# A change to a kernel

A Trainium2 kernel in raw Bass. Each change is traced through the code before it is run; then its result is given, and at the end why.

## The inputs

From the reference program:

~~~python
kernel_name = 'mk_conv_attn_hybrid_d2_conv_nhwc128_r4_65f8a1'
~~~

The reference program's inputs, by name, type and shape:

~~~text
x: float32 [8, 16, 16, 32]
L0_conv_w_in: float32 [32, 32]
L0_conv_b_in: float32 [32]
L0_conv_dw_w: float32 [3, 3, 1, 32]
L0_conv_dw_b: float32 [32]
L0_conv_ln_g: float32 [32]
L0_conv_ln_b: float32 [32]
L0_conv_w_off: float32 [32, 144]
L0_conv_b_off: float32 [144]
L0_conv_w_msk: float32 [32, 72]
L0_conv_b_msk: float32 [72]
L0_conv_w_out: float32 [32, 32]
L0_conv_b_out: float32 [32]
L1_ffn_router_w: float32 [32, 8]
L1_ffn_router_b: float32 [8]
L1_ffn_expert_w: float32 [8, 32, 32]
L1_ffn_expert_b: float32 [8, 32]
~~~

## The kernel

This version passes the check below. Parts that the changes do not touch are left out, as marked.

~~~python
from contextlib import ExitStack
import concourse.bass as bass
from concourse import mybir
F32 = mybir.dt.float32
I32 = mybir.dt.int32
ALU = mybir.AluOpType
ACT = mybir.ActivationFunctionType
AX = mybir.AxisListType.X
NI, H, W, C = 8, 16, 16, 32
P = NI * H
G, GC = 8, 4
K = 3
NP = K * K
NOFF, NMSK = 2 * NP * G, NP * G
NPROJ = NOFF + NMSK
PAD = 2 * NI
D = K
TW = 2 * K - 1
NX = 4
CHUNKS = tuple((x0, NX) for x0 in range(0, W, NX))
NCH = len(CHUNKS)
NJ = W * G
SLOTS = 3
PADY = K - 1
HP = H + 2 * PADY
VECTOR_PAIRS = ((0, 0), (1, 0), (0, 1), (0, 2), (1, 1), (1, 2))
POOL_PAIRS = ((2, 0), (2, 1), (2, 2))
PAIRS_OF_ROW = (((0, 0),), ((1, 0), (0, 1)), ((0, 2), (2, 0), (1, 1)), ((2, 1), (1, 2)), ((2, 2),))
PIECES = (((0, 2), (2, 5)), ((0, 5),), ((0, 5),), ((0, 5),), ((0, 2), (2, 4), (4, 5)))
HALVES = 2
GA = 2
GI = NI // GA
GT = GI * HALVES
NT = NI * HALVES
NE = 8
GN_EPS, CONV_EPS, LN_EPS = 1e-5, 1e-6, 1e-5
SCORE_BOUND = float(C)
LOG_EXP = "natural_log_exp_and_others"
OUT_OF_RACE = -1e30
WARM = {"start": 5, "group sums": 5, "squares": 4, "normalised": 1, "hats": 22, "layer norm": 5,
        "projection weights": 1}
def bcast(ap, dim, n):
    shape = list(ap.shape)
    return ap.unsqueeze(dim).to_broadcast(shape[:dim] + [n] + shape[dim:])
def hybrid_block(nc, a, out):
    with ExitStack() as ctx:
        def sb(name, shape, dt=F32):
            return ctx.enter_context(nc.sbuf_tensor(name, shape, dt))
        def sem(name):
            return ctx.enter_context(nc.semaphore(name))
# ... lines 51 to 64 left out
        ident = wide_ident[:, PAD:PAD + P]
        same_channel = sb("same_channel", [P, C])
        chan_mean = sb("chan_mean", [P, 4, C])
        quad_mask = sb("quad_mask", [P, 4])
        tile_mask = sb("tile_mask", [GT * NE, GT])
        ones = sb("ones", [P, P])
        neg_bound = sb("neg_bound", [P, 1])
# ... lines 72 to 134 left out
        tok = sb("tok", [P, NT, C])
        tok_s = sb("tok_s", [P, NT])
        tok_c = sb("tok_c", [P, NT, C])
        tok_q = sb("tok_q", [P, NT, C])
        tok_v = sb("tok_v", [P, NT])
        tok_d = sb("tok_d", [P, NT])
        tok_r = sb("tok_r", [P, NT])
        lnT = sb("lnT", [P, GA, HALVES, P])
        x_ctok = sb("x_ctok", [P, NT, C])
        w_mean = sb("w_mean", [P, 4])
        w_out_c = sb("w_out_c", [P, 4, C])
        same_quad = sb("same_quad", [P, 4, C])
        probs = image_all[:, 0:H // 2, :].rearrange("p y j -> p (y j)").rearrange(
            "p (n h s) -> p n h s", n=NI, h=HALVES)
        att_d = sb("att_d", [P, NT])
        att_r = sb("att_r", [P, NT])
        late = prod[:, :, :, :, :].rearrange("p a b k j -> p (a b k j)")
        def late_part(i):
            return late[:, i * NT * C:(i + 1) * NT * C]
        sqT = late_part(1).rearrange("p (a t) -> p a t", a=GA)
        rT = late_part(7).rearrange("p (a t) -> p a t", a=GA)
        tok2 = late_part(0).rearrange("p (t c) -> p t c", c=C)
        attT = late_part(5).rearrange("p (a t) -> p a t", a=GA)
        att = late_part(6).rearrange("p (t c) -> p t c", c=C)
        ln2T = late_part(2).rearrange("p (a h t) -> p a h t", a=GA, h=HALVES)
        logit = sb("logit", [P, NT, NE])
        lsame = sb("lsame", [P, NT, NE])
# ... lines 162 to 172 left out
        ps = ctx.enter_context(nc.psum_tensor("ps", [P, 8, 512], F32))
        image_dram = nc.dram_tensor("image_dram", [P, W * C], F32).ap()
# ... lines 175 to 184 left out
            sem(n) for n in ("xT_done", "vec_T", "ln_T", "x_mean", "x_var", "conv_done", "x_proj_done", "conv_T",
                             "proj_done", "coef_done", "image_T", "flag_sum", "taps_used", "samp_T", "conv_out",
                             "tokT_done", "varT_done", "ln_back", "scores_done", "pv_done", "att_done", "ln2T_done", "logits_done", "gateT_done",
                             "experts_done", "residual_done", "bias_done"))
        (tap_cols_ready, vec_cols_ready, ln_cols_ready, gn_rstd_ready, conv_squared, conv_rstd_ready, x_proj_ready, lower_ready, gT_ready, probs_ready, abs_ready,
         my_ready, over_ready, sampT_ready, sqT_ready, rT_ready, exp_done, attT_ready, ln2T_ready,
         tok2_squared, tok2_rstd_ready, gap_exp, gateT_ready, act_gated, result_ready) = (
            sem(n) for n in ("tap_cols_ready", "vec_cols_ready", "ln_cols_ready", "gn_rstd_ready", "conv_squared", "conv_rstd_ready", "x_proj_ready", "lower_ready",
                             "gT_ready", "probs_ready", "abs_ready", "my_ready", "over_ready", "sampT_ready",
                             "sqT_ready", "rT_ready", "exp_done", "attT_ready", "ln2T_ready",
                             "tok2_squared", "tok2_rstd_ready", "gap_exp", "gateT_ready", "act_gated", "result_ready"))
        (centring_ready, chan_mean_ready, x_summed, x_segments, x_normed, conv_summed, conv_normed,
         logits_read, upper_ready, last_hats, first_my, rden_ready, vector_weighted, image_ready, flag_ready, taps_ready, far_done, w_out_c_ready, samp_ready, sampT_copied, tok_ready, tok_centred, lnT_ready, att_ready,
         tok2_centred, tok2_summed, logits_kept, gap_ready, chosen, rtotal_ready, gate_s_ready, gated_ready, vector_summed, last_result_ready) = (
            sem(n) for n in ("centring_ready", "chan_mean_ready", "x_summed", "x_segments", "x_normed",
                             "conv_summed", "conv_normed", "logits_read", "upper_ready", "last_hats", "first_my", "rden_ready", "vector_weighted", "image_ready",
                             "flag_ready", "taps_ready", "far_done", "w_out_c_ready", "samp_ready", "sampT_copied", "tok_ready", "tok_centred",
                             "lnT_ready", "att_ready", "tok2_centred", "tok2_summed", "logits_kept", "gap_ready",
                             "chosen", "rtotal_ready", "gate_s_ready", "gated_ready", "vector_summed", "last_result_ready"))
        block = ctx.enter_context(nc.Block())
        def pbank(b, n=512, at=0):
            return ps[:, b, at:at + n]
        proj_ps = ps[:, :, :].rearrange("p b (t j) -> p (b t) j", t=2)
        CHUNK_SLOT = (12, 8, 4, 0)
        ACT_LOWER = (2, 3)
        COEF = (0, 2)
        MY = (4, 5)
        SAMPLED, SPARE = 6, 7
        SAMP_T = (7, 1, 2, 3)
        TOK_T, VAR_T = (5, 0), (4, 1)
        CONV_OUT, PV = 2, 6
        SCORE = (4, 5, 6, 7, 0, 1, 2, 3)
        LN_BACK = 4
        EXPERT = (5, 3, 4, 1, 0, 3, 4, 2)
        EXPERT_ORDER = (0, 1, 2, 3, 4, 7, 5, 6)
        GATE_T = 5
        ACT_GATED = (3, 7)
        VECTOR_GATED = (0, 1, 2, 4, 5, 6)
        POOL_SUMS = ((0, 0, 2), (1, 0, 2))
        def pixels_of(ty):
            lo, hi = max(0, K - 1 - ty), min(H, H + K - 1 - ty)
            return lo, hi
        def columns_of(ch):
            x0, nx = CHUNKS[ch]
            return slice(x0 * G, (x0 + nx) * G)
        def offsets_of(ch):
            slot = CHUNK_SLOT[ch]
            return proj_ps[:, slot:slot + NX, 0:NOFF].rearrange("p x (s g) -> p x s g", g=G)
        def hats_of(ch, d):
            return hat[:, :, d, columns_of(ch)].rearrange("p s (x g) -> p x s g", g=G)
        def my_bank(i):
            return pbank(MY[i % 2], K * NJ).rearrange("p (k j) -> p k j", k=K)
        def y_weights(engine, ky, dy, dst):
            return engine.tensor_tensor(dst, prob[:, ky:NP:K, :], hat[:, NP + ky:2 * NP:K, dy, :], ALU.mult)
        def x_weights(engine, ky, dy, rows):
            return engine.tensor_tensor(prod[:, ky, dy].rearrange("p (k d) j -> p k d j", d=D), bcast(rows, 2, D),
                                        hat[:, ky:NP:K, :, :], ALU.mult)
        def coef_rows(ty, t0, t1):
            b = COEF[ty % len(COEF)]
            return ps[:, b:b + 2, :].rearrange("p b j -> p (b j)")[:, t0 * P:t1 * P]
        def pieces_ready(ty, piece):
            return sum(len(p) for p in PIECES[:ty]) + piece + 1
        sampled = pbank(SAMPLED, GC * NJ).rearrange("p (c j) -> p j c", c=GC)
        def tokens_of(t, ga, side):
            return t.rearrange("n y (b s h) c -> s (y b) n (h c)", s=2, h=HALVES)[side, :, ga * GI:(ga + 1) * GI, :]
        def on_chip(buf, ga, side):
            return buf[64 * side:64 * side + 64, ga, :, :, :].rearrange("p n h c -> p n (h c)")
        def gated_by_channel(ga, q0, q1):
            return gated[:, ga, q0:q1, :, :, :].rearrange("p q h e c -> p (q h) (e c)").rearrange("p t (c e) -> p t c e", e=NE)
        @block.sync
        def _(sp):
# ... lines 256 to 275 left out
            sp.dma_start(router_b_all[:, :], a["router_b"].unsqueeze(0).to_broadcast([P, NE])).then_inc(late_in, 16)
            sp.wait_ge(image_ready, 1)
            for tx in (0, 1, 3, 4):
                lo, hi = max(0, G * (K - 1 - tx)), min(P, P + G * (K - 1 - tx))
                shift = G * (tx - (K - 1))
                sp.dma_start(images[lo:hi, tx, :, :, :], images[lo + shift:hi + shift, K - 1, :, :, :]).then_inc(img_in, 16)
            sp.wait_ge(flag_ready, 1)
            far = sp.value_load(flag[0:1, 0:1], min_val=0, max_val=1)
            with sp.If(far > 0):
# ... lines 285 to 295 left out
            sp.dma_start(tokens_of(out, 1, 0), on_chip(result, 1, 0)).then_inc(stored, 16)
            sp.wait_ge(stored, GA * 2 * 16)
        @block.gpsimd
        def _(g):
            count = [0]
            def then(ins):
                count[0] += 1
                ins.then_inc(pool_step, 1)
                g.wait_ge(pool_step, count[0])
            def where(view, pattern, base, mult, op, fill):
                return g.affine_select(out=view, in_=view, compare_op=op, fill=fill, base=base,
                                       pattern=pattern, channel_multiplier=mult)
# ... lines 308 to 342 left out
            ins.then_inc(proj_w_ready, 1)
            g.memset(images[:, K - 1, :, 0:PADY, :], 0.0)
            then(g.memset(images[:, K - 1, :, PADY + H:HP, :], 0.0))
            then(g.memset(images[0:32, 0:2, :, :, :], 0.0))
            then(g.memset(images[96:128, 3:5, :, :, :], 0.0))
            for ty in range(K - 1):
                ins = g.memset(taps[:, ty, :, :, 0:NI * pixels_of(ty)[0]], 0.0)
            ins.then_inc(edges_ready, 1)
            g.wait_ge(edges_ready, 1)
            g.wait_ge(tok_in, 5 * 16)
            xt = x_tok[:, :, :, :, :].rearrange("p a n h c -> p (a n h) c")
            g.tensor_tensor(xt, xt, bcast(b_out_all[:, :], 1, NT), ALU.add).then_inc(x_tok_ready, 1)
            g.tensor_scalar(same_quad[:, :, :], bcast(quad_mask[:, :], 2, C), 1.0, None, ALU.mult).then_inc(late_ready, 1)
            g.wait_ge(late_in, 8 * 16)
            g.tensor_tensor(w_out_bd[:, :, :], bcast(w_out4[:, :], 1, 4), bcast(quad_mask[:, :], 2, C),
                            ALU.mult).then_inc(late_ready, 1)
            g.tensor_tensor(router_bd[:, :, :], bcast(router4[:, :], 1, 4), bcast(quad_mask[:, :], 2, NE),
                            ALU.mult).then_inc(late_ready, 1)
            then(g.memset(tile_mask[:, :], 1.0))
            then(where(tile_mask[:, :], [[-NE, GT]], 0, 1, ALU.is_ge, 0.0))
            then(where(tile_mask[:, :], [[NE, GT]], NE - 1, -1, ALU.is_ge, 0.0))
            g.tensor_tensor(expert_b_bd[:, :, :], bcast(expert_b8[:, :], 1, GT),
                            bcast(tile_mask[:, :], 2, C), ALU.mult).then_inc(late_ready, 1)
            g.iota(priority[:, :], [[-1, NE]], base=NE, channel_multiplier=0,
                   allow_small_or_imprecise_dtypes=True)
# ... lines 368 to 373 left out
            g.iota(pixel_no[:, :], [[1, W]], base=0, channel_multiplier=0,
                   allow_small_or_imprecise_dtypes=True).then_inc(late_ready, 1)
            for ch in range(NCH - 1):
                j = columns_of(ch)
                g.wait_ge(abs_ready, ch + 1)
                g.tensor_scalar(hat[:, :, 1, j], absoff[:, :, j], -1.0, 1.0, ALU.mult, ALU.add).then_inc(middle_ready, 1)
                if ch not in ACT_LOWER:
                    g.wait_ge(upper_ready, ch + 1)
                    g.tensor_tensor(hat[:, :, 0, j], absoff[:, :, j], hat[:, :, 2, j], ALU.subtract).then_inc(pool_lower_ready, 1)
            g.wait_ge(probs_ready, NCH)
            g.wait_ge(lower_ready, len(ACT_LOWER))
            g.wait_ge(pool_lower_ready, NCH - len(ACT_LOWER))
            g.wait_ge(upper_ready, NCH)
            def rows_for_vector(*numbers):
                for i in numbers:
                    y_weights(g, *VECTOR_PAIRS[i], my[:, VECTOR_PAIRS[i][0], VECTOR_PAIRS[i][1]]).then_inc(my_made, 1)
            def own_pair(i):
                ky, dy = POOL_PAIRS[i]
                then(y_weights(g, ky, dy, my[:, ky, dy]))
                x_weights(g, ky, dy, my[:, ky, dy]).then_inc(pool_weighted, 1)
            g.wait_ge(first_my, 1)
            rows_for_vector(1)
            g.wait_ge(last_hats, 1)
            g.wait_ge(middle_ready, NCH - 1)
            rows_for_vector(2, 3, 4)
# ... lines 399 to 416 left out
            for ga in range(GA):
                t = slice(ga * GT, (ga + 1) * GT)
                g.wait_ge(tok_centred, ga + 1)
                g.tensor_scalar(tok[:, t, :], tok[:, t, :], -1.0, None, ALU.add).then_inc(tok_less_ready, 1)
            for ga in range(GA):
                t = slice(ga * GT, (ga + 1) * GT)
                g.wait_ge(att_ready, ga + 1)
                g.wait_ge(tok_less_ready, ga + 1)
                g.tensor_tensor(tok2[:, t, :], att[:, t, :], tok[:, t, :], ALU.add).then_inc(tok2_ready, 1)
            g.wait_ge(rtotal_ready, 1)
            g.wait_ge(chosen, 1)
# ... lines 428 to 436 left out
        def _(pe):
            def keep_warm(bank, n):
                for _ in range(n):
                    pe.matmul(pbank(bank, P), ident, ident, start=True, stop=True)
# ... lines 441 to 450 left out
            def over_segments(at, even, odd):
                mean = chan_mean[:, :, :].rearrange("p q c -> p (q c)")
                pe.matmul(pbank(0, NI, at), mean, even, start=True, stop=False)
                return pe.matmul(pbank(0, NI, at), mean, odd, start=False, stop=True)
# ... lines 455 to 504 left out
            def add_weights(ty):
                if ty >= len(COEF):
                    pe.wait_ge(taps_ready, pieces_ready(ty - len(COEF), len(PIECES[ty - len(COEF)]) - 1))
                first = [True, True]
                for ky, dy in PAIRS_OF_ROW[ty]:
                    if (ky, dy) in VECTOR_PAIRS:
                        pe.wait_ge(vector_weighted, VECTOR_PAIRS.index((ky, dy)) + 1)
                    else:
                        pe.wait_ge(pool_weighted, POOL_PAIRS.index((ky, dy)) + 1)
# ... lines 514 to 521 left out
            def add_taps(ty):
                for piece, (t0, t1) in enumerate(PIECES[ty]):
                    pe.wait_ge(taps_ready, pieces_ready(ty, piece))
                    for tx in range(t0, t1):
                        for c in range(GC):
                            last = NI * pixels_of(ty)[1]
                            ins = pe.matmul(ps[0:last, SAMPLED, c * NJ:(c + 1) * NJ], taps[:, ty % SLOTS, tx, c, 0:last], ident,
                                            start=(ty == 0 and tx == 0 and c == 0),
                                            stop=(ty == TW - 1 and tx == TW - 1), is_transpose=True,
                                            skip_group_check=True)
                ins.then_inc(taps_used, 1)
            pe.wait_ge(upper_ready, 1)
            pe.wait_ge(abs_ready, 1)
            for c in range(GC):
# ... lines 536 to 543 left out
            pe.wait_ge(x_proj_ready, 1)
            pe.matmul(ps[0:1, SPARE, 0:1], over_all[:, :], ones[:, 0:1], start=True, stop=True).then_inc(flag_sum, 1)
            add_taps(1)
            add_weights(3)
# ... lines 548 to 551 left out
            def centred_input(ga):
                for h in range(HALVES):
                    i = ga * GT + h * GI
                    pe.matmul(pbank(TOK_T[ga], P, h * P), x_ctok[:, i:i + GI, :], ident,
                              start=(h == 0), stop=False, skip_group_check=True)
            def tokens_channels_first(ga):
                for h in range(HALVES):
                    for side in range(2):
                        for q in range(GI):
                            ins = pe.matmul(pbank(TOK_T[ga], 64, h * P + side * 64)[q * C:(q + 1) * C, :],
                                            w_out_c[:, 2 * side + h, :], sampT[:, ga * GI + q, :, :], start=False,
                                            stop=(h == HALVES - 1 and side == 1), skip_group_check=True)
                ins.then_inc(tokT_done, 1)
            def variance(ga):
                pe.wait_ge(late_ready, 1)
                pe.wait_ge(sqT_ready, ga + 1)
                pe.matmul(pbank(VAR_T[ga], HALVES * P), same_quad[:, :, :], sqT[:, ga, :], start=True, stop=True).then_inc(varT_done, 1)
            pe.wait_ge(x_proj_ready, 1)
            pe.wait_ge(x_ctok_ready, GA)
            centred_input(0)
            for b in range(4):
                pe.wait_ge(samp_ready, b + 1)
                pe.transpose(pbank(SAMP_T[b], P), samp[:, b * 4 * G:(b + 1) * 4 * G, :].rearrange("p j c -> p (j c)"),
                             ident).then_inc(samp_T, 1)
            centred_input(1)
            pe.wait_ge(w_out_c_ready, 1)
            pe.wait_ge(sampT_ready, 2)
            pe.wait_ge(sampT_copied, 2)
            tokens_channels_first(0)
            tokens_channels_first(1)
            variance(0)
            variance(1)
            def tokens_first(ga):
                for side in range(2):
                    out_ps = ps[64 * side:64 * side + 64, CONV_OUT + ga, 0:GT * C].rearrange("p (h n c) -> p h n c", h=HALVES, n=GI)
                    for n in range(GI):
                        ins = pe.matmul(out_ps[:, :, n, :], sampT[:, ga * GI + n, :, :],
                                        w_out_bd[:, 2 * side:2 * side + 2, :], start=True, stop=True)
                ins.then_inc(conv_out, 1)
            def channels_first(bank, src, ga):
                for h in range(HALVES):
                    i = ga * GT + h * GI
                    t = pe.transpose(pbank(bank, P, h * P), src[:, i:i + GI, :], ident)
                return t
            def scores(ga):
                pe.wait_ge(lnT_ready, ga + 1)
                for q in range(GI):
                    if SCORE[ga * GI + q] >= CONV_OUT and ga == 1:
                        pe.wait_ge(tok_ready, SCORE[ga * GI + q] - CONV_OUT + 1)
                    for h in range(HALVES):
                        ins = pe.matmul(pbank(SCORE[ga * GI + q], 2 * P, h * 2 * P), lnT[q * C:(q + 1) * C, ga, h, :],
                                        lnT[q * C:(q + 1) * C, ga, :, :], start=True, stop=True)
                    if q % 2 == 1:
                        ins.then_inc(scores_done, 1)
            def values_back():
                pe.wait_ge(exp_done, 1)
                for ga in range(GA):
                    for h in range(HALVES):
                        ins = pe.transpose(pbank(LN_BACK, P, (ga * HALVES + h) * P), lnT[:, ga, h, :], ident)
                ins.then_inc(ln_back, 1)
            def weighted(ga):
                pe.wait_ge(exp_done, 2 + ga)
                pe.wait_ge(values_ready, ga + 1)
                for h in range(HALVES):
                    for q in range(GI):
                        ins = pe.matmul(ps[q * C:(q + 1) * C, PV + ga, 0:HALVES * P], tok_q[:, ga * GT + h * GI + q, :],
                                        probs[:, ga * GI + q, h, :], start=(h == 0), stop=(h == HALVES - 1))
                ins.then_inc(pv_done, 1)
            def att_to_tokens(ga):
                pe.wait_ge(attT_ready, ga + 1)
                for h in range(HALVES):
                    ins = pe.transpose(pbank(PV + ga, P, (HALVES + h) * P), attT[:, ga, h * P:(h + 1) * P], ident)
                ins.then_inc(att_done, 1)
            def router(ga):
                pe.wait_ge(ln2T_ready, ga + 1)
                for h in range(HALVES):
                    ins = pe.matmul(pbank(PV + ga, GI * NE, h * GI * NE), ln2T[:, ga, h, :], router_bd[:, :, :],
                                    start=True, stop=True)
                ins.then_inc(logits_done, 1)
            def residual(ga):
                pe.wait_ge(tok2_ready, ga + 1)
                pe.wait_ge(logits_kept, ga + 1)
                pe.matmul(pbank(PV + ga, GT * C), ident, tok2[:, ga * GT:(ga + 1) * GT, :], start=True, stop=False,
                          skip_group_check=True)
            def turn_gates():
                pe.wait_ge(gate_ready, 1)
                pe.wait_ge(gated_ready, 1)
                for ga in range(GA):
                    ins = pe.transpose(ps[0:GT * NE, GATE_T, ga * P:(ga + 1) * P], gate[:, ga * GT:(ga + 1) * GT, :], ident)
                ins.then_inc(gateT_done, 1)
            def chosen_bias(ga):
                pe.wait_ge(gateT_ready, 1)
                return pe.matmul(pbank(PV + ga, GT * C), gateT[:, ga, :], expert_b_bd[:, :, :], start=False, stop=(ga == 1),
                                 skip_group_check=True)
            def total(ga, q0, q1):
                return pbank(PV + ga, GT * C).rearrange("p (h q c) -> p h q c", h=HALVES, q=GI)[:, :, q0:q1, :]
            def experts(n):
                ga, q = n // GI, n % GI
                if n in (5, 6):
                    pe.wait_ge(gated_ready, n - 3)
                for h in range(HALVES):
                    ins = pe.matmul(pbank(EXPERT[n], NE * C, h * NE * C), ln2T[q * C:(q + 1) * C, ga, h, :],
                                    expert4[q * C:(q + 1) * C, :, :], start=True, stop=True)
                ins.then_inc(experts_done, 1)
            for ga in range(GA):
                tokens_first(ga)
                scores(ga)
            values_back()
            weighted(0)
            att_to_tokens(0)
            weighted(1)
            pe.wait_ge(tok2_centred, 1)
            channels_first(2, tok_c, 0).then_inc(ln2T_done, 1)
            att_to_tokens(1)
            pe.wait_ge(late_ready, 5)
            router(0)
            pe.wait_ge(tok2_centred, 2)
            channels_first(2, tok_c, 1).then_inc(ln2T_done, 1)
            router(1)
            for n in EXPERT_ORDER[:6]:
                experts(n)
            residual(0)
            residual(1)
            turn_gates()
            experts(5)
            experts(6)
# ... lines 678 to 680 left out
            pe.matmul(total(0, 0, GI), ident, moe[:, 0].rearrange("p q h c -> p h q c"), start=False, stop=True,
                      skip_group_check=True).then_inc(residual_done, 1)
            chosen_bias(1).then_inc(bias_done, 1)
        @block.scalar
        def _(act):
            count = [0]
            def then(ins):
                count[0] += 1
                ins.then_inc(act_step, 1)
                act.wait_ge(act_step, count[0])
            def inv_sqrt(dst, log, src, epsilon, scale):
                then(act.activation(log, src, ACT.Ln, bias=epsilon, scale=scale))
                return act.activation(dst, log, ACT.Exp, scale=-0.5)
# ... lines 694 to 719 left out
            for lo, hi, n in ((0, 2, 96), (2, 5, 96), (5, 6, 32)):
                act.wait_ge(conv_T, 1 if lo == 0 else 2)
                at = (lo if lo == 0 else lo - 2) * P
                act.activation(gT[0:n, lo:hi, :].rearrange("p t j -> p (t j)"),
# ... lines 724 to 727 left out
            def exponentials(ch):
                act.wait_ge(logits_read, ch + 1)
                act.activation(prob[:, :, columns_of(ch)], prob[:, :, columns_of(ch)], ACT.Exp).then_inc(probs_ready, 1)
            def magnitudes(ch):
                act.activation(absoff[:, :, columns_of(ch)].rearrange("p s (x g) -> p x s g", g=G), offsets_of(ch),
                               ACT.Abs).then_inc(abs_ready, 1)
            def lower_hats(ch):
                act.activation(hats_of(ch, 0), offsets_of(ch), ACT.Relu, scale=-1.0).then_inc(lower_ready, 1)
            exponentials(0)
            act.wait_ge(upper_ready, 1)
            for ch in range(NCH):
                if ch == NCH - 1:
# ... lines 740 to 743 left out
                if ch + 1 < NCH:
                    exponentials(ch + 1)
                    act.wait_ge(upper_ready, ch + 2)
            def keep_rows(i):
                ky, dy = VECTOR_PAIRS[i]
                act.wait_ge(my_made, i)
                if i >= 2:
                    act.wait_ge(vector_weighted, i - 1)
                act.activation(my_bank(i), my[:, ky, dy], ACT.Copy).then_inc(my_ready, 1)
            for i in range(1, 5):
# ... lines 754 to 757 left out
            act.wait_ge(middle_ready, NCH - 1)
            act.wait_ge(last_hats, 1)
            act.activation(absoff[:, :, :], absoff[:, :, :], ACT.Relu,
                           bias=minus_one[:, :], accum_out=over_all[:, :]).then_inc(over_ready, 1)
            keep_rows(5)
            for b in (0, 2):
# ... lines 764 to 766 left out
            def squares_channels_first(ga):
                act.wait_ge(tokT_done, ga + 1)
                act.activation(sqT[:, ga, :], pbank(TOK_T[ga], HALVES * P), ACT.Square).then_inc(sqT_ready, 1)
            def deviation_channels_first(ga):
                act.wait_ge(varT_done, ga + 1)
                inv_sqrt(rT[:, ga, :], rT[:, ga, :], pbank(VAR_T[ga], HALVES * P), eps[:, 0:1], 1.0 / C).then_inc(rT_ready, 1)
            def squares(ga, centred, squared):
                g = slice(ga * GT, (ga + 1) * GT)
                act.wait_ge(centred, ga + 1)
                act.activation(tok_q[:, g, :], tok_c[:, g, :], ACT.Square).then_inc(squared, 1)
            def deviation(ga, summed, times, ready):
                g = slice(ga * GT, (ga + 1) * GT)
                act.wait_ge(summed, times)
                inv_sqrt(tok_r[:, g], tok_d[:, g], tok_v[:, g], eps[:, 0:1], 1.0 / C).then_inc(ready, 1)
            def exp_scores(n0, n1):
                act.wait_ge(scores_done, n1 // 2)
                b = SCORE[n0]
                act.activation(probs[:, n0:n1, :, :].rearrange("p n h s -> p (n h s)"),
                               ps[:, b:b + n1 - n0, :].rearrange("p b j -> p (b j)"), ACT.Exp, bias=neg_bound[:, :]).then_inc(exp_done, 1)
            def keep_attT():
                act.wait_ge(pv_done, GA)
                act.activation(attT[:, 1, :], pbank(PV + 1, HALVES * P), ACT.Copy).then_inc(attT_ready, 1)
            def keep_ln2T(ga):
                act.wait_ge(ln2T_done, ga + 1)
                act.activation(ln2T[:, ga, :, :].rearrange("p h t -> p (h t)"), pbank(2, 2 * P), ACT.Copy
                               ).then_inc(ln2T_ready, 1)
            def gate_experts(n, h):
                ga, q = n // GI, n % GI
                act.wait_ge(experts_done, EXPERT_ORDER.index(n) + 1)
                for e in range(NE):
                    ins = act.activation(gated_by_channel(ga, q, q + 1)[:, h, :, e], pbank(EXPERT[n], C, (h * NE + e) * C), ACT.Copy,
                                         scale=gate_s[:, ga * GT + h * GI + q, e:e + 1])
                return ins
            def keep_gateT():
                act.wait_ge(gateT_done, 1)
                act.activation(gateT[:, :, :].rearrange("p a j -> p (a j)"), ps[0:GT * NE, GATE_T, 0:GA * P], ACT.Copy
                               ).then_inc(gateT_ready, 1)
            for ga in range(GA):
                squares_channels_first(ga)
            for ga in range(GA):
                deviation_channels_first(ga)
            exp_scores(0, 2)
            exp_scores(2, 4)
            exp_scores(4, 8)
            keep_attT()
            squares(0, tok2_centred, tok2_squared)
            keep_ln2T(0)
            deviation(0, tok2_summed, 1, tok2_rstd_ready)
            squares(1, tok2_centred, tok2_squared)
            keep_ln2T(1)
            deviation(1, tok2_summed, 2, tok2_rstd_ready)
            act.wait_ge(gap_ready, 1)
            act.activation(top[:, 2, :], top[:, 1, :], ACT.Exp).then_inc(gap_exp, 1)
            act.wait_ge(gate_s_ready, 1)
            gate_experts(3, 0)
            keep_gateT()
# ... lines 823 to 834 left out
        def _(v):
            count = [0]
            def then(ins):
                count[0] += 1
                ins.then_inc(step, 1)
                v.wait_ge(step, count[0])
            v.wait_ge(consts, 1)
            then(v.tensor_reduce(same_channel[:, :], ident.rearrange("p (q c) -> p c q", c=C), AX, ALU.add))
            v.tensor_scalar(chan_mean[:, :, :], bcast(same_channel[:, :], 1, 4), 1.0 / 8, None, ALU.mult).then_inc(chan_mean_ready, 1)
            v.tensor_scalar(centring[:, :], same_channel[:, :], -1.0 / C, None, ALU.add).then_inc(centring_ready, 1)
            v.wait_ge(xT_done, 1)
            xT = pbank(4).rearrange("p (b y n) -> p b y n", b=4, n=NI)
# ... lines 847 to 863 left out
            v.wait_ge(conv_squared, 1)
            v.tensor_reduce(c_sum[:, :], c_sq[:, :].rearrange("p (x c) -> p x c", c=C), AX, ALU.add).then_inc(conv_summed, 1)
            v.wait_ge(conv_rstd_ready, 1)
            v.tensor_tensor(c_norm[:, :].rearrange("p (x c) -> p x c", c=C),
# ... lines 868 to 872 left out
            v.tensor_tensor(image, pbank(3).rearrange("p (c j) -> p c j", c=GC), bcast(b_in_cols[:, :], 2, P),
                            ALU.add).then_inc(image_ready, 1)
            def mask_logits(ch):
                slot = CHUNK_SLOT[ch]
                v.wait_ge(proj_done, ch + 1)
                logits = proj_ps[:, slot:slot + NX, NOFF:NPROJ]
                lm = l_max[:, columns_of(ch)].rearrange("p (x g) -> p x g", g=G)
                then(v.tensor_reduce(lm, logits.rearrange("p x (s g) -> p x g s", g=G), AX, ALU.max))
                v.tensor_tensor(prob[:, :, columns_of(ch)].rearrange("p s (x g) -> p x s g", g=G),
                                logits.rearrange("p x (s g) -> p x s g", g=G), bcast(lm, 2, NP),
                                ALU.subtract).then_inc(logits_read, 1)
            def upper_hats(ch):
                v.tensor_scalar(hats_of(ch, 2), offsets_of(ch), 0.0, None, ALU.max).then_inc(upper_ready, 1)
            def products(ty):
                v.wait_ge(coef_done, ty + 1)
                if ty >= SLOTS:
                    v.wait_ge(taps_used, ty - SLOTS + 1)
                y0, y1 = pixels_of(ty)
                for t0, t1 in PIECES[ty]:
                    v.tensor_tensor(taps[:, ty % SLOTS, t0:t1, :, y0 * NI:y1 * NI],
                                    bcast(coef_rows(ty, t0, t1).rearrange("p (t j) -> p t j", j=P)[:, :, y0 * NI:y1 * NI], 2, GC),
                                    images[:, t0:t1, :, ty + y0:ty + y1, :].rearrange("p t c y n -> p t c (y n)"),
                                    ALU.mult).then_inc(taps_ready, 1)
            def weights(i):
                if i > 0:
                    v.wait_ge(my_ready, i)
                x_weights(v, *VECTOR_PAIRS[i], my_bank(i)).then_inc(vector_weighted, 1)
# ... lines 900 to 923 left out
            v.wait_ge(flag_sum, 1)
            v.tensor_scalar(flag[:, :], ps[0:1, SPARE, 0:1], 0.0, None, ALU.is_gt).then_inc(flag_ready, 1)
            products(3)
            v.wait_ge(flag_ready, 1)
            far = v.value_load(flag[0:1, 0:1], min_val=0, max_val=1)
            products(4)
            v.wait_ge(den_ready, 1)
            v.reciprocal(rden[:, :], den[:, :]).then_inc(rden_ready, 1)
            v.wait_ge(late_ready, 2)
            then(v.tensor_reduce(w_mean[:, :], w_out_bd[:, :, :], AX, ALU.add))
            v.scalar_tensor_tensor(out=w_out_c[:, :, :], in0=bcast(w_mean[:, :], 2, C), scalar=-1.0 / C, in1=w_out_bd[:, :, :],
                                   op0=ALU.mult, op1=ALU.add).then_inc(w_out_c_ready, 1)
            with v.If(far > 0):
                v.wait_ge(img_spread, NI * 16)
# ... lines 938 to 952 left out
                def nearness(coords, number):
                    v.tensor_scalar(gen_d, coords[:, :, :], number, 1.0, ALU.subtract, ALU.add)
                    v.drain()
                    v.tensor_scalar(gen_q, gen_d, -1.0, 2.0, ALU.mult, ALU.add)
                    v.drain()
                    v.tensor_tensor(gen_d, gen_d, gen_q, ALU.min)
                    v.drain()
# ... lines 960 to 979 left out
                v.drain()
            v.drain().then_inc(far_done, 1)
            v.wait_ge(taps_used, TW)
            v.wait_ge(far_done, 1)
            v.wait_ge(rden_ready, 1)
            for b in range(4):
                j = slice(b * NJ // 4, (b + 1) * NJ // 4)
                v.tensor_tensor(samp[:, j, :], sampled[:, j, :], bcast(rden[:, j], 2, GC), ALU.mult).then_inc(samp_ready, 1)
            for b in (1, 3):
                v.wait_ge(samp_T, b + 1)
                v.tensor_copy(sampT[:, :, :, b].rearrange("p n y -> p y n"),
                              pbank(SAMP_T[b], P).rearrange("p (y n) -> p y n", n=NI)).then_inc(sampT_copied, 1)
            def group(ga):
                return slice(ga * GT, (ga + 1) * GT)
            def centre(ga, src, centred):
                g = group(ga)
                then(v.tensor_reduce(tok_s[:, g], src[:, g, :], AX, ALU.add))
                v.scalar_tensor_tensor(out=tok_c[:, g, :], in0=bcast(tok_s[:, g], 2, C), scalar=-1.0 / C,
                                       in1=src[:, g, :], op0=ALU.mult, op1=ALU.add).then_inc(centred, 1)
            def sum_squares(ga, squared):
                v.wait_ge(squared, ga + 1)
                return v.tensor_reduce(tok_v[:, group(ga)], tok_q[:, group(ga), :], AX, ALU.add)
            def tokens(ga):
                v.wait_ge(conv_out, ga + 1)
                v.tensor_tensor(tok[:, group(ga), :].rearrange("p (h n) c -> p h n c", h=HALVES),
                                     pbank(CONV_OUT + ga, GT * C).rearrange("p (h n c) -> p h n c", h=HALVES, n=GI),
                                x_tok[:, ga, :, :, :].rearrange("p n h c -> p h n c"), ALU.add).then_inc(tok_ready, 1)
            def normalise(ga):
                v.wait_ge(rT_ready, ga + 1)
                v.tensor_tensor(lnT[:, ga, :, :].rearrange("p h t -> p (h t)"), pbank(TOK_T[ga], HALVES * P), rT[:, ga, :],
                                ALU.mult).then_inc(lnT_ready, 1)
            def values(ga):
                v.wait_ge(ln_back, 1)
                v.tensor_scalar(tok_q[:, group(ga), :].rearrange("p t c -> p (t c)"), pbank(LN_BACK, GT * C, ga * GT * C), 1.0, None,
                                ALU.add).then_inc(values_ready, 1)
            v.wait_ge(x_tok_ready, 1)
            for ga in range(GA):
                normalise(ga)
                tokens(ga)
            values(0)
            values(1)
            for ga in range(GA):
                v.wait_ge(tok_ready, ga + 1)
                centre(ga, tok, tok_centred)
            def attended(ga):
                g = group(ga)
                v.wait_ge(att_done, ga + 1)
                o = pbank(PV + ga, GT * C, HALVES * P).rearrange("p (t c) -> p t c", c=C)
                then(v.tensor_reduce(att_d[:, g], o, AX, ALU.add))
                then(v.reciprocal(att_r[:, g], att_d[:, g]))
                v.scalar_tensor_tensor(out=att[:, g, :], in0=o, scalar=float(C), in1=bcast(att_r[:, g], 2, C),
                                       op0=ALU.mult, op1=ALU.mult).then_inc(att_ready, 1)
                v.wait_ge(att_ready, ga + 1)
                v.scalar_tensor_tensor(out=tok_c[:, g, :], in0=att[:, g, :], scalar=-1.0, in1=tok_c[:, g, :],
                                       op0=ALU.add, op1=ALU.add).then_inc(tok2_centred, 1)
            def logits(ga):
                g = group(ga)
                v.wait_ge(logits_done, ga + 1)
                v.wait_ge(tok2_rstd_ready, ga + 1)
                v.tensor_tensor(logit[:, g, :], pbank(PV + ga, GT * NE).rearrange("p (t e) -> p t e", e=NE),
                                bcast(tok_r[:, g], 2, NE), ALU.mult).then_inc(logits_kept, 1)
                v.wait_ge(logits_kept, ga + 1)
                then(v.tensor_tensor(logit[:, g, :], logit[:, g, :], bcast(router_b_all[:, :], 1, GT), ALU.add))
            def choose():
# ... lines 1044 to 1051 left out
                then(v.scalar_tensor_tensor(out=l_rest[:, :, :], in0=first[:, :, :], scalar=OUT_OF_RACE,
                                            in1=l_rest[:, :, :], op0=ALU.mult, op1=ALU.add))
                v.tensor_reduce(gap, l_rest[:, :, :], AX, ALU.max).then_inc(gap_ready, 1)
                v.wait_ge(gap_ready, 1)
                then(v.tensor_tensor(marks, l_rest[:, :, :], bcast(gap, 2, NE), ALU.is_equal))
                then(v.tensor_tensor(marks, marks, bcast(priority[:, :], 1, NT), ALU.mult))
                v.tensor_reduce(mark, marks, AX, ALU.max)
                v.wait_ge(gap_exp, 1)
                then(v.tensor_scalar(total, e, 1.0, None, ALU.add))
                v.reciprocal(rtotal, total).then_inc(rtotal_ready, 1)
                then(v.tensor_tensor(second[:, :, :], marks, bcast(mark, 2, NE), ALU.is_equal))
                v.wait_ge(rtotal_ready, 1)
                v.tensor_tensor(scaled, rtotal, tok_r[:, :], ALU.mult)
                then(v.tensor_tensor(second[:, :, :], second[:, :, :], bcast(e, 2, NE), ALU.mult))
                v.tensor_tensor(second[:, :, :], first[:, :, :], second[:, :, :], ALU.add).then_inc(chosen, 1)
                v.wait_ge(chosen, 1)
                v.tensor_tensor(gate_s[:, :, :], second[:, :, :], bcast(scaled, 2, NE), ALU.mult).then_inc(gate_s_ready, 1)
                v.wait_ge(gate_s_ready, 1)
            def gated_experts(n):
                ga, q = n // GI, n % GI
                by_image = gate_s[:, group(ga), :].rearrange("p (h q) e -> p q h e", h=HALVES)
                v.wait_ge(experts_done, EXPERT_ORDER.index(n) + 1)
                v.tensor_tensor(gated[:, ga, q, :, :, :], pbank(EXPERT[n]).rearrange("p (h e c) -> p h e c", h=HALVES, e=NE),
                                bcast(by_image[:, q, :, :], 3, C), ALU.mult).then_inc(gated_ready, 1)
            v.wait_ge(pv_done, 1)
            v.tensor_copy(attT[:, 0, :], pbank(PV, HALVES * P)).then_inc(attT_ready, 1)
            attended(0)
            sum_squares(0, tok2_squared).then_inc(tok2_summed, 1)
            attended(1)
            v.wait_ge(late_ready, 5)
            logits(0)
            sum_squares(1, tok2_squared).then_inc(tok2_summed, 1)
            logits(1)
            choose()
            def sum_experts(n):
                ga, q = n // GI, n % GI
                by_channel = gated[:, ga, q, :, :, :].rearrange("p h e c -> p h c e")
                if n in ACT_GATED:
                    v.wait_ge(act_gated, ACT_GATED.index(n) + 1)
                    by_channel = gated_by_channel(ga, q, q + 1)
                else:
                    v.wait_ge(gated_ready, VECTOR_GATED.index(n) + 1)
                v.tensor_reduce(moe[:, ga, q, :, :], by_channel, AX, ALU.add).then_inc(vector_summed, 1)
            gated_experts(0)
            gated_experts(1)
# ... lines 1097 to 1110 left out
_ARGS = {"x": "x", "L0_conv_w_in": "w_in", "L0_conv_b_in": "b_in", "L0_conv_dw_w": "dw_w",
# ... lines 1112 to 1115 left out
def kernel(**inputs):
# ... lines 1117 to 1121 left out
    for name, short in _ARGS.items():
        arr = np.ascontiguousarray(inputs[name])
        arrays[f"in_{short}"] = arr
        aps[short] = nc.dram_tensor(f"in_{short}", arr.shape, F32, kind="ExternalInput").ap()
    out = nc.dram_tensor("out_dram", (NI, H, W, C), F32, kind="ExternalOutput").ap()
# ... lines 1127 to 1129 left out
~~~

## The check

Each version is built for the chip and then run in the instruction-level simulator with its race detector on. The run must end, and the outputs must be finite and agree with the reference within bounds. A version can fail by a data race, a semaphore race, a deadlock, NaN or inf, wrong values, a read of memory that it has not written, or a refusal by the build. The simulator fills memory that was never written with NaN and refuses most reads of bytes that still belong to an earlier tile.

## Change 1, to the kernel above

~~~diff
--- before.py
+++ after.py
@@ -144,9 +144,9 @@
         w_mean = sb("w_mean", [P, 4])
         w_out_c = sb("w_out_c", [P, 4, C])
         same_quad = sb("same_quad", [P, 4, C])
+        ident_sums = sb("ident_sums", [P, P + GI])
         probs = image_all[:, 0:H // 2, :].rearrange("p y j -> p (y j)").rearrange(
             "p (n h s) -> p n h s", n=NI, h=HALVES)
-        att_d = sb("att_d", [P, NT])
         att_r = sb("att_r", [P, NT])
         late = prod[:, :, :, :, :].rearrange("p a b k j -> p (a b k j)")
         def late_part(i):
@@ -213,7 +213,8 @@
         SAMP_T = (7, 1, 2, 3)
         TOK_T, VAR_T = (5, 0), (4, 1)
         CONV_OUT, PV = 2, 6
-        SCORE = (4, 5, 6, 7, 0, 1, 2, 3)
+        SCORE = (4, 0)
+        ATT_OUT = (0, 1)
         LN_BACK = 4
         EXPERT = (5, 3, 4, 1, 0, 3, 4, 2)
         EXPERT_ORDER = (0, 1, 2, 3, 4, 7, 5, 6)
@@ -352,6 +353,8 @@
             g.wait_ge(tok_in, 5 * 16)
             xt = x_tok[:, :, :, :, :].rearrange("p a n h c -> p (a n h) c")
             g.tensor_tensor(xt, xt, bcast(b_out_all[:, :], 1, NT), ALU.add).then_inc(x_tok_ready, 1)
+            g.tensor_scalar(ident_sums[:, 0:P], ident, 1.0, None, ALU.mult)
+            g.tensor_scalar(ident_sums[:, P:P + GI], quad_mask[:, :], 1.0, None, ALU.mult)
             g.tensor_scalar(same_quad[:, :, :], bcast(quad_mask[:, :], 2, C), 1.0, None, ALU.mult).then_inc(late_ready, 1)
             g.wait_ge(late_in, 8 * 16)
             g.tensor_tensor(w_out_bd[:, :, :], bcast(w_out4[:, :], 1, 4), bcast(quad_mask[:, :], 2, C),
@@ -593,34 +596,33 @@
                     i = ga * GT + h * GI
                     t = pe.transpose(pbank(bank, P, h * P), src[:, i:i + GI, :], ident)
                 return t
-            def scores(ga):
+            def scores(ga, h):
                 pe.wait_ge(lnT_ready, ga + 1)
+                if ga == 1 and h == 1:
+                    pe.wait_ge(tok_ready, GA)
                 for q in range(GI):
-                    if SCORE[ga * GI + q] >= CONV_OUT and ga == 1:
-                        pe.wait_ge(tok_ready, SCORE[ga * GI + q] - CONV_OUT + 1)
-                    for h in range(HALVES):
-                        ins = pe.matmul(pbank(SCORE[ga * GI + q], 2 * P, h * 2 * P), lnT[q * C:(q + 1) * C, ga, h, :],
-                                        lnT[q * C:(q + 1) * C, ga, :, :], start=True, stop=True)
-                    if q % 2 == 1:
-                        ins.then_inc(scores_done, 1)
+                    ins = pe.matmul(pbank(SCORE[ga] + 2 * h + q // 2, 2 * P, q % 2 * 2 * P), lnT[q * C:(q + 1) * C, ga, h, :],
+                                    lnT[q * C:(q + 1) * C, ga, :, :], start=True, stop=True)
+                ins.then_inc(scores_done, 1)
             def values_back():
                 pe.wait_ge(exp_done, 1)
                 for ga in range(GA):
                     for h in range(HALVES):
                         ins = pe.transpose(pbank(LN_BACK, P, (ga * HALVES + h) * P), lnT[:, ga, h, :], ident)
                 ins.then_inc(ln_back, 1)
-            def weighted(ga):
-                pe.wait_ge(exp_done, 2 + ga)
+            def weighted(ga, h):
+                pe.wait_ge(exp_done, max(2, 2 * ga + h + 1))
                 pe.wait_ge(values_ready, ga + 1)
-                for h in range(HALVES):
-                    for q in range(GI):
-                        ins = pe.matmul(ps[q * C:(q + 1) * C, PV + ga, 0:HALVES * P], tok_q[:, ga * GT + h * GI + q, :],
-                                        probs[:, ga * GI + q, h, :], start=(h == 0), stop=(h == HALVES - 1))
-                ins.then_inc(pv_done, 1)
+                for q in range(GI):
+                    ins = pe.matmul(ps[q * C:(q + 1) * C, PV + ga, 0:HALVES * P], tok_q[:, ga * GT + h * GI + q, :],
+                                    probs[:, ga * GI + q, h, :], start=(h == 0), stop=(h == HALVES - 1))
+                if h == HALVES - 1:
+                    ins.then_inc(pv_done, 1)
             def att_to_tokens(ga):
                 pe.wait_ge(attT_ready, ga + 1)
                 for h in range(HALVES):
-                    ins = pe.transpose(pbank(PV + ga, P, (HALVES + h) * P), attT[:, ga, h * P:(h + 1) * P], ident)
+                    ins = pe.matmul(pbank(ATT_OUT[ga], P + GI, h * (P + GI)), attT[:, ga, h * P:(h + 1) * P], ident_sums[:, :],
+                                    start=True, stop=True)
                 ins.then_inc(att_done, 1)
             def router(ga):
                 pe.wait_ge(ln2T_ready, ga + 1)
@@ -653,16 +655,21 @@
                     ins = pe.matmul(pbank(EXPERT[n], NE * C, h * NE * C), ln2T[q * C:(q + 1) * C, ga, h, :],
                                     expert4[q * C:(q + 1) * C, :, :], start=True, stop=True)
                 ins.then_inc(experts_done, 1)
-            for ga in range(GA):
-                tokens_first(ga)
-                scores(ga)
+            tokens_first(0)
+            scores(0, 0)
+            scores(0, 1)
+            tokens_first(1)
+            scores(1, 0)
             values_back()
-            weighted(0)
+            scores(1, 1)
+            weighted(0, 0)
+            weighted(0, 1)
+            weighted(1, 0)
             att_to_tokens(0)
-            weighted(1)
+            weighted(1, 1)
+            att_to_tokens(1)
             pe.wait_ge(tok2_centred, 1)
             channels_first(2, tok_c, 0).then_inc(ln2T_done, 1)
-            att_to_tokens(1)
             pe.wait_ge(late_ready, 5)
             router(0)
             pe.wait_ge(tok2_centred, 2)
@@ -778,11 +785,11 @@
                 g = slice(ga * GT, (ga + 1) * GT)
                 act.wait_ge(summed, times)
                 inv_sqrt(tok_r[:, g], tok_d[:, g], tok_v[:, g], eps[:, 0:1], 1.0 / C).then_inc(ready, 1)
-            def exp_scores(n0, n1):
-                act.wait_ge(scores_done, n1 // 2)
-                b = SCORE[n0]
-                act.activation(probs[:, n0:n1, :, :].rearrange("p n h s -> p (n h s)"),
-                               ps[:, b:b + n1 - n0, :].rearrange("p b j -> p (b j)"), ACT.Exp, bias=neg_bound[:, :]).then_inc(exp_done, 1)
+            def exp_scores(ga, h):
+                act.wait_ge(scores_done, 2 * ga + h + 1)
+                b = SCORE[ga] + 2 * h
+                act.activation(probs[:, ga * GI:(ga + 1) * GI, h, :], ps[:, b:b + 2, :].rearrange("p b (q s) -> p (b q) s", q=2),
+                               ACT.Exp, bias=neg_bound[:, :]).then_inc(exp_done, 1)
             def keep_attT():
                 act.wait_ge(pv_done, GA)
                 act.activation(attT[:, 1, :], pbank(PV + 1, HALVES * P), ACT.Copy).then_inc(attT_ready, 1)
@@ -805,9 +812,9 @@
                 squares_channels_first(ga)
             for ga in range(GA):
                 deviation_channels_first(ga)
-            exp_scores(0, 2)
-            exp_scores(2, 4)
-            exp_scores(4, 8)
+            for ga in range(GA):
+                for h in range(HALVES):
+                    exp_scores(ga, h)
             keep_attT()
             squares(0, tok2_centred, tok2_squared)
             keep_ln2T(0)
@@ -1013,22 +1020,25 @@
                 v.tensor_scalar(tok_q[:, group(ga), :].rearrange("p t c -> p (t c)"), pbank(LN_BACK, GT * C, ga * GT * C), 1.0, None,
                                 ALU.add).then_inc(values_ready, 1)
             v.wait_ge(x_tok_ready, 1)
-            for ga in range(GA):
-                normalise(ga)
-                tokens(ga)
+            normalise(0)
+            tokens(0)
+            normalise(1)
+            v.wait_ge(tok_ready, 1)
+            centre(0, tok, tok_centred)
+            tokens(1)
+            v.wait_ge(tok_ready, 2)
+            centre(1, tok, tok_centred)
             values(0)
             values(1)
-            for ga in range(GA):
-                v.wait_ge(tok_ready, ga + 1)
-                centre(ga, tok, tok_centred)
             def attended(ga):
                 g = group(ga)
                 v.wait_ge(att_done, ga + 1)
-                o = pbank(PV + ga, GT * C, HALVES * P).rearrange("p (t c) -> p t c", c=C)
-                then(v.tensor_reduce(att_d[:, g], o, AX, ALU.add))
-                then(v.reciprocal(att_r[:, g], att_d[:, g]))
-                v.scalar_tensor_tensor(out=att[:, g, :], in0=o, scalar=float(C), in1=bcast(att_r[:, g], 2, C),
-                                       op0=ALU.mult, op1=ALU.mult).then_inc(att_ready, 1)
+                o = pbank(ATT_OUT[ga], HALVES * (P + GI)).rearrange("p (h t) -> p h t", h=HALVES)
+                inverse = att_r[:, g].rearrange("p (h n) -> p h n", h=HALVES)
+                then(v.reciprocal(inverse, o[:, :, P:P + GI]))
+                v.scalar_tensor_tensor(out=att[:, g, :].rearrange("p (h n) c -> p h n c", h=HALVES),
+                                       in0=o[:, :, 0:P].rearrange("p h (n c) -> p h n c", n=GI), scalar=float(C),
+                                       in1=bcast(inverse, 3, C), op0=ALU.mult, op1=ALU.mult).then_inc(att_ready, 1)
                 v.wait_ge(att_ready, ga + 1)
                 v.scalar_tensor_tensor(out=tok_c[:, g, :], in0=att[:, g, :], scalar=-1.0, in1=tok_c[:, g, :],
                                        op0=ALU.add, op1=ALU.add).then_inc(tok2_centred, 1)
~~~

### Trace

1. Hunks in diff order.
   - New SBUF `ident_sums` [P, 132]; `att_d` [P, 16] removed.
   - `SCORE` becomes (4, 0), with `ATT_OUT = (0, 1)`.
   - Pool writes `ident_sums` in two parts before `same_quad`.
   - `scores` and `weighted` are rewritten per (ga, h), `att_to_tokens` is rewritten too, and the PE order changes.
   - `exp_scores(ga, h)` reads two banks, four times over.
   - Vector interleaves `centre` with `tokens`, and `values` moves after both.
   - `attended` reads `ATT_OUT` and takes its sums from the extra columns.

2. Are `ident_sums` bytes written before PE reads them? Pool writes columns 0:128 from `ident` and 128:132 from `quad_mask` (4 columns, GI = 4). Then `same_quad` does `.then_inc(late_ready, 1)`. Each Q7 core takes its share of the instructions in turn, and completion needs all eight cores, so that increment covers both earlier writes. The printed count (`same_quad` 1, `w_out_bd` 2) agrees with Vector's wait for 2 before it reads `w_out_bd`. PE waits `late_ready` 1 in `variance(0)`, long before `att_to_tokens`. Both new instructions read and write SBUF only, on the same partitions, and neither reads the other's output. Net SBUF growth is 528 - 64 = 464 bytes a partition; the total cannot be formed because declarations are left out.

3. Are the new sums right? `attT` has partitions (q, c). Multiplying its transpose by `ident_sums` gives 128 transposed columns plus 4 columns, column q being the sum over the 32 channels of q. This replaces `tensor_reduce(att_d)`. The two h outputs occupy columns 0:132 and 132:264 of one bank, under 512. The second `start=True` clears bits but not data, and nothing accumulates there. In `attended`, `o` is [P, 2, 132], the reciprocal input is [P, 2, 4], and the main input is [P, 2, 4, 32]. The `inverse` broadcast is [P, 2, 4, 32] and `att` splits t = h*4+n alike. Only one tensor input is in PSUM. `then` orders the reciprocal before its use. In `in0` n and c merge, and in the broadcast h and n merge, so no pattern is too deep. Values agree.

4. Do the score indices match? `exp_scores(0, 0)` reads banks 4 and 5 as [P, 4, 256]; entry 2b+q is q = 0..3, written at bank 4+q//2, column (q%2)*256. Output `probs[:, 0:4, 0, :]` is [P, 4, 256]. Trip (1, 1) uses banks 2 and 3 and writes `probs[:, 4:8, 1, :]`. `weighted` reads `probs[:, ga*GI+q, h, :]`, the same entries.

5. Counts. `scores_done` rises to 1, 2, 3, 4, and ACT waits 1, 2, 3, 4. `exp_done` rises 1 to 4. `weighted` waits 2, 2, 3, 4; `values_back` waits 1. PE before `scores(1, 1)` waits `tok_ready` 2. Vector reaches it through `normalise(1)`, `centre(0)`, `tokens(1)`, which need `rT_ready` 2 and `conv_out` 2, both issued earlier. Vector `values` then waits `ln_back`, already fed by `exp_done` 1. No cycle appears.

6. Bank reuse between engines.
   - Banks 4 and 5: VAR_T[0] and TOK_T[0] are read before `lnT_ready` 1.
   - Banks 6 and 7: `samp_ready` and both sampT waits precede.
   - Banks 0 and 1: `lnT_ready` 2.
   - Banks 2 and 3: `tok_ready` 2.
   - `values_back` overwrites bank 4 after `exp_done` 1.
   - `weighted(0, 0)` writes bank 6 after `exp_done` 2, and `weighted(1, 0)` writes bank 7 under the same cover.
   - `att_to_tokens(0)` writes bank 0 and the next one bank 1, after `exp_done` 3 in `weighted(1, 0)`.
   - `channels_first` writes bank 2 after `exp_done` 4.
   - `experts(3)` and `experts(4)` write banks 1 and 0 after `tok2_centred` 2, which follows both reads of `ATT_OUT`.
   All are closed by waits.

7. Does splitting `weighted` break accumulation? For h = 0 each q starts its own 32-partition quadrant; h = 1 adds with start=False. Between `weighted(1, 0)` and `weighted(1, 1)` the only writes go to bank 0, so bank 7's bits stay set. `attT_ready` cannot be met by ACT's increment early: `keep_attT` waits `pv_done` 2, issued after PE has passed `attT_ready` 1.

8. Vector reordering. `centre(0)` reads `tok` group 0 after `tok_ready` 1 and writes `tok_c`; Pool subtracts from `tok` only after `tok_centred`. `values` writes `tok_q`, which `centre` does not touch. ACT's `squares(0)` overwrites `tok_q` group 0 after `tok2_centred` 1, behind PE's reads. Closed.

9. Do PE writes share a bank safely? In `scores(0, 0)`, q = 0 uses `lnT[0:32]` and writes bank 4 columns 0:256. Next, q = 1 uses `lnT[32:64]` and writes bank 4 columns 256:512. Both have K = 32 and output partitions 0:128. Operand start partitions 0 and 32 select row tiles 0 and 32. Previously bank `SCORE[ga*GI+q]` held a single q, and its two writes were from one row tile. Now q = 2 and 3 do the same in bank 5, and the remaining three calls repeat it in every other bank pair.

10. Is there an order between those two? Between q = 0 and q = 1 there is no wait; the only increment follows q = 3. The Trainium skill's PSUM page says different row tiles may not access one bank at the same time, that software must synchronise them, and that such writes into one bank and quadrant raise `PSUM_COLLISION`. Its TensorE page says distinct row groups run concurrently, with starts about 4 ns apart, while each streams 256 columns. Completion in program order does not separate overlapping streams, and disjoint columns do not help. `experts`, also row-tiled, keeps one row tile per bank between waits. `tokens_channels_first` and `weighted` use column tiles, which are allowed.

11. Weighing. Data, counts and cross-engine reuse all hold, and so do the new sums. The one fault is the unsynchronised pair of row tiles in one bank, met first at bank 4 in `scores(0, 0)` and present on every schedule. The uncertainty is whether the race detector models conflicts within the PE queue. The forecast is a PSUM bank conflict.

Verdict before the run: it fails with a data race (chance of passing: 42 in 100).

### Result

The version failed with a data race.

~~~text
PsumBankConflict: PSUM bank conflict (core 0): PE WRITE(ps) and the earlier PE WRITE(ps) both use PSUM bank 4, partitions 0-31, and nothing orders them: the earlier instruction is PE instruction #341 and engine PE is only synchronized with PE instructions through #331. PSUM collision: two Tensor Engine matmuls from different row tiles (stationary operands at SBUF partitions 0 and 32, tiling mode 32x128) write the same PSUM bank quadrant (partitions 0-127 and 0-127) without ordering. The PE array runs different row tiles of one tiling mode concurrently; on trn2 this is NRT error 1004 (PSUM_COLLISION) at 4 or more fp32 columns per matmul and silently wrong sums at 1-2 columns.
Prior Instruction I-658 :  PE Matmult wait:S[lnT_ready]>=1 out=[dt.float32@ps_set+2048:[[4096, 128], [1, 256]]] in=[dt.float32@lnT_set:[[512, 32], [1, 256]], dt.float32@lnT_set:[[512, 32], [1, 128]]] start_tensor_calc=True stop_tensor_calc=True tile_size=(32, 128) tile_position=(0, 0) 
Current Instruction I-659 :  PE Matmult out=[dt.float32@ps_set+2304:[[4096, 128], [1, 256]]] in=[dt.float32@lnT_set+16384:[[512, 32], [1, 256]], dt.float32@lnT_set+16384:[[512, 32], [1, 128]]] start_tensor_calc=True stop_tensor_calc=True tile_size=(32, 128) tile_position=(32, 0) 
~~~

## Trying a fix

Steps 9 and 10 found this. I-658 is q = 0, row tile (0, 0), bank 4; I-659 is q = 1, row tile (32, 0), same bank. A repair can order each bank's two row tiles; one wait after q = 0 and 2 mends all four `scores` calls and keeps the layout.

~~~diff
--- before.py
+++ after.py
@@ -601,8 +601,11 @@
                 if ga == 1 and h == 1:
                     pe.wait_ge(tok_ready, GA)
-                for q in range(GI):
-                    ins = pe.matmul(pbank(SCORE[ga] + 2 * h + q // 2, 2 * P, q % 2 * 2 * P), lnT[q * C:(q + 1) * C, ga, h, :],
-                                    lnT[q * C:(q + 1) * C, ga, :, :], start=True, stop=True)
-                ins.then_inc(scores_done, 1)
+                for turn in range(2):
+                    if turn == 1:
+                        pe.wait_ge(scores_done, 4 * ga + 2 * h + 1)
+                    for q in (turn, turn + 2):
+                        ins = pe.matmul(pbank(SCORE[ga] + 2 * h + q // 2, 2 * P, q % 2 * 2 * P), lnT[q * C:(q + 1) * C, ga, h, :],
+                                        lnT[q * C:(q + 1) * C, ga, :, :], start=True, stop=True)
+                    ins.then_inc(scores_done, 1)
             def values_back():
                 pe.wait_ge(exp_done, 1)
@@ -787,5 +790,5 @@
                 inv_sqrt(tok_r[:, g], tok_d[:, g], tok_v[:, g], eps[:, 0:1], 1.0 / C).then_inc(ready, 1)
             def exp_scores(ga, h):
-                act.wait_ge(scores_done, 2 * ga + h + 1)
+                act.wait_ge(scores_done, 2 * (2 * ga + h + 1))
                 b = SCORE[ga] + 2 * h
                 act.activation(probs[:, ga * GI:(ga + 1) * GI, h, :], ps[:, b:b + 2, :].rearrange("p b (q s) -> p (b q) s", q=2),
~~~

Each turn writes two different banks, and the second turn waits for the first, so no bank has two unordered row tiles. `scores_done` now rises to 8: PE waits 1, 3, 5, 7 and ACT waits 2, 4, 6, 8, each after its own increment is issued. No bytes or semaphores are added. The remaining risk is a fault in `att_to_tokens` or the Vector order that the early stop hid; the trace's waits make that unlikely. Chance of passing: 87 in 100.

The patched version passed the check.

The pass bears out the cause and shows no second fault; the patched version was not run on a chip. The patch cures the fault and keeps the two-bank layout and the order of calls. It gives up the overlap between the two turns: q = 1 also waits for q = 2, which is in another bank. One bank per q, both halves in it, would need no such wait, but `exp_scores` would have to follow.

## Why change 1 failed

The deciding rule stands in the message and in the Trainium skill's PSUM page: different row tiles may not write one bank and quadrant at the same time, and software must order them. Before the change, `pbank(SCORE[ga * GI + q], 2 * P, h * 2 * P)` with eight entries gave each bank one q, so both of its writes came from one row tile.

A chip would be harmed too: the skill page gives error 1004 at 4 or more fp32 columns, and here each matmul writes 256 (this kernel on a chip: not run).

The trace in hindsight. The forecast was right, and steps 9 and 10 decided it; both hold. The result settles the doubt in step 11, "whether the race detector models conflicts within the PE queue": it does, for different row tiles. Step 6 rests partly on left-out lines, since the ACT increments of `sampT_ready` are not printed. Step 2 could not form the space total, for the same reason; the build went through. The trace named no second fault, and the run of the patched version showed none. The sums through `ident_sums`, cleared in steps 2 and 3, stay in the patched version.

To carry over. When a change packs several matmuls with K below 128 into one PSUM bank, list for each bank the start partition of every stationary operand. Two different row tiles of one tiling mode in one bank and quadrant need a wait or an explicit drain between them, even on the same engine and at disjoint columns.
